# Narrower masked score columns for the first query tile and for single-block tiles: `whole` and `score_cuts`

A Trainium2 kernel in raw Bass, reviewed for correctness before it was run.

## The reference

~~~python
import numpy as np
import jax
import jax.numpy as jnp
def _softmax(x, axis=-1):
    return jax.nn.softmax(x, axis=axis)
def _gelu(x):
    return jax.nn.gelu(x, approximate=True)
def _silu(x):
    return jax.nn.silu(x)
def _sigmoid(x):
    return jax.nn.sigmoid(x)
def _layernorm(x, axis=-1, eps=1e-05):
    m = jnp.mean(x, axis=axis, keepdims=True)
    v = jnp.var(x, axis=axis, keepdims=True)
    return (x - m) / jnp.sqrt(v + eps)
def _scatter_add(tgt, idx, src, axis=0):
    return tgt.at[idx].add(src)
def _segment_sum(src, seg, n):
    return jax.ops.segment_sum(src, seg, n)
kernel_name = 'mk_prb_d1_jaxref_r4_6cadab'
def setup_inputs(seed: int=0):
    np.random.seed(seed)
    _w = jnp.asarray
    def _L0_attn_setup():
        import jax, jax.numpy as jnp
        import numpy as np
        HIDDEN = 512
        N_HEAD = 16
        N_KV_HEAD = 8
        Q_LORA = 192
        KV_LORA = 128
        ROPE_DIM = 64
        NOPE_DIM = 128
        V_DIM = 128
        ROPE_BASE = 10000.0
        EPS = 1e-06
        SCALE = (NOPE_DIM + ROPE_DIM) ** (-0.5)
        def rms_norm(x, w):
            var = jnp.mean(jnp.square(x), axis=-1, keepdims=True)
            return x * jax.lax.rsqrt(var + EPS) * w
        def rotate_half(x):
            x1, x2 = jnp.split(x, 2, axis=-1)
            return jnp.concatenate([-x2, x1], axis=-1)
        def rope_cos_sin(seq_len, dtype=jnp.float32):
            inv_freq = 1.0 / ROPE_BASE ** (jnp.arange(0, ROPE_DIM, 2, dtype=jnp.float32) / ROPE_DIM)
            pos = jnp.arange(seq_len, dtype=jnp.float32)
            freqs = jnp.outer(pos, inv_freq)
            emb = jnp.concatenate([freqs, freqs], axis=-1)
            return (jnp.cos(emb).astype(dtype), jnp.sin(emb).astype(dtype))
        key = jax.random.key(seed)
        ks = jax.random.split(key, 12)
        B, T = (2, 512)
        def w(k, shape):
            fan_in = shape[0]
            return jax.random.normal(k, shape, dtype=jnp.float32) * (1.0 / np.sqrt(fan_in))
        return {'x': jax.random.normal(ks[0], (B, T, HIDDEN), dtype=jnp.float32), 'Wq_down': w(ks[1], (HIDDEN, Q_LORA)), 'q_norm_w': jnp.ones((Q_LORA,), jnp.float32), 'Wq_up': w(ks[2], (Q_LORA, N_HEAD * NOPE_DIM)), 'Wq_pe': w(ks[3], (Q_LORA, N_HEAD * ROPE_DIM)), 'Wkv_down': w(ks[4], (HIDDEN, KV_LORA)), 'kv_norm_w': jnp.ones((KV_LORA,), jnp.float32), 'Wkv_up': w(ks[5], (KV_LORA, N_KV_HEAD * (V_DIM + V_DIM))), 'Wk_pe': w(ks[6], (HIDDEN, ROPE_DIM)), 'k_pe_norm_w': jnp.ones((ROPE_DIM,), jnp.float32), 'Wo': w(ks[7], (N_HEAD * V_DIM, HIDDEN))}
    _L0_attn_in = _L0_attn_setup()
    def _L0_ffn_setup():
        import jax, jax.numpy as jnp
        import numpy as np
        def ternary_quantize(t, threshold, scale):
            return jnp.where(t > threshold, scale, jnp.where(t < -threshold, -scale, 0.0)).astype(t.dtype)
        key = jax.random.key(seed)
        k1, k2, k3 = jax.random.split(key, 3)
        B, S, D = (4, 1024, 512)
        x = jax.random.normal(k1, (B, S, D), dtype=jnp.float32)
        weight = jax.random.normal(k2, (D, D), dtype=jnp.float32) * 0.02
        rram_variation = jax.random.normal(k3, (D, D), dtype=jnp.float32) * 0.05
        return {'x': x, 'weight': weight, 'rram_variation': rram_variation}
    _L0_ffn_in = _L0_ffn_setup()
    _d = {'L0_attn_x': _L0_attn_in['x'], 'L0_attn_Wq_down': _L0_attn_in['Wq_down'], 'L0_attn_q_norm_w': _L0_attn_in['q_norm_w'], 'L0_attn_Wq_up': _L0_attn_in['Wq_up'], 'L0_attn_Wq_pe': _L0_attn_in['Wq_pe'], 'L0_attn_Wkv_down': _L0_attn_in['Wkv_down'], 'L0_attn_kv_norm_w': _L0_attn_in['kv_norm_w'], 'L0_attn_Wkv_up': _L0_attn_in['Wkv_up'], 'L0_attn_Wk_pe': _L0_attn_in['Wk_pe'], 'L0_attn_k_pe_norm_w': _L0_attn_in['k_pe_norm_w'], 'L0_attn_Wo': _L0_attn_in['Wo'], 'L0_ffn_weight': _L0_ffn_in['weight'], 'L0_ffn_rram_variation': _L0_ffn_in['rram_variation']}
    _x0 = _d['L0_attn_x']
    _d['L0_attn_x'] = jax.random.normal(jax.random.fold_in(jax.random.key(seed), 1), (4, 1024, 512), dtype=_x0.dtype)
    del _x0
    return _d
def reference(L0_attn_x, L0_attn_Wq_down, L0_attn_q_norm_w, L0_attn_Wq_up, L0_attn_Wq_pe, L0_attn_Wkv_down, L0_attn_kv_norm_w, L0_attn_Wkv_up, L0_attn_Wk_pe, L0_attn_k_pe_norm_w, L0_attn_Wo, L0_ffn_weight, L0_ffn_rram_variation):
    def _L0_attn_ref(x, Wq_down, q_norm_w, Wq_up, Wq_pe, Wkv_down, kv_norm_w, Wkv_up, Wk_pe, k_pe_norm_w, Wo):
        import jax, jax.numpy as jnp
        import numpy as np
        HIDDEN = 512
        N_HEAD = 16
        N_KV_HEAD = 8
        Q_LORA = 192
        KV_LORA = 128
        ROPE_DIM = 64
        NOPE_DIM = 128
        V_DIM = 128
        ROPE_BASE = 10000.0
        EPS = 1e-06
        SCALE = (NOPE_DIM + ROPE_DIM) ** (-0.5)
        def rms_norm(x, w):
            var = jnp.mean(jnp.square(x), axis=-1, keepdims=True)
            return x * jax.lax.rsqrt(var + EPS) * w
        def rotate_half(x):
            x1, x2 = jnp.split(x, 2, axis=-1)
            return jnp.concatenate([-x2, x1], axis=-1)
        def rope_cos_sin(seq_len, dtype=jnp.float32):
            inv_freq = 1.0 / ROPE_BASE ** (jnp.arange(0, ROPE_DIM, 2, dtype=jnp.float32) / ROPE_DIM)
            pos = jnp.arange(seq_len, dtype=jnp.float32)
            freqs = jnp.outer(pos, inv_freq)
            emb = jnp.concatenate([freqs, freqs], axis=-1)
            return (jnp.cos(emb).astype(dtype), jnp.sin(emb).astype(dtype))
        B, T, C = x.shape
        c_Q = rms_norm(x @ Wq_down, q_norm_w)
        q_nop = (c_Q @ Wq_up).reshape(B, T, N_HEAD, NOPE_DIM)
        q_pe = (c_Q @ Wq_pe).reshape(B, T, N_HEAD, ROPE_DIM)
        c_KV = rms_norm(x @ Wkv_down, kv_norm_w)
        kv_up = c_KV @ Wkv_up
        k_nop, v = jnp.split(kv_up, 2, axis=-1)
        k_nop = k_nop.reshape(B, T, N_KV_HEAD, V_DIM)
        v = v.reshape(B, T, N_KV_HEAD, V_DIM)
        group = N_HEAD // N_KV_HEAD
        k_nop = jnp.repeat(k_nop, group, axis=2)
        v = jnp.repeat(v, group, axis=2)
        k_pe = rms_norm(x @ Wk_pe, k_pe_norm_w).reshape(B, T, 1, ROPE_DIM)
        q_nop = q_nop.transpose(0, 2, 1, 3)
        q_pe = q_pe.transpose(0, 2, 1, 3)
        k_nop = k_nop.transpose(0, 2, 1, 3)
        k_pe = k_pe.transpose(0, 2, 1, 3)
        v = v.transpose(0, 2, 1, 3)
        cos, sin = rope_cos_sin(T, x.dtype)
        cos = cos[None, None]
        sin = sin[None, None]
        q_pe = q_pe * cos + rotate_half(q_pe) * sin
        k_pe = k_pe * cos + rotate_half(k_pe) * sin
        k_pe = jnp.broadcast_to(k_pe, (B, N_HEAD, T, ROPE_DIM))
        q = jnp.concatenate([q_nop, q_pe], axis=-1)
        k = jnp.concatenate([k_nop, k_pe], axis=-1)
        scores = jnp.einsum('bhqd,bhkd->bhqk', q, k) * SCALE
        mask = jnp.tril(jnp.ones((T, T), dtype=bool))
        scores = jnp.where(mask[None, None], scores, jnp.finfo(scores.dtype).min)
        attn = jax.nn.softmax(scores, axis=-1)
        y = jnp.einsum('bhqk,bhkd->bhqd', attn, v)
        y = y.transpose(0, 2, 1, 3).reshape(B, T, N_HEAD * V_DIM)
        return y @ Wo
    def _L0_ffn_ref(x, weight, rram_variation):
        import jax, jax.numpy as jnp
        import numpy as np
        def ternary_quantize(t, threshold, scale):
            return jnp.where(t > threshold, scale, jnp.where(t < -threshold, -scale, 0.0)).astype(t.dtype)
        TH_X, SC_X = (0.33, 0.5)
        TH_W, SC_W = (0.2, 0.6)
        x_q = ternary_quantize(x, TH_X, SC_X)
        w_q = ternary_quantize(weight, TH_W, SC_W)
        w_rram = w_q + rram_variation
        return jnp.einsum('bsd,od->bso', x_q, w_rram)
    x = L0_attn_x
    xn = _layernorm(x, axis=-1)
    x = x + _L0_attn_ref(xn, L0_attn_Wq_down, L0_attn_q_norm_w, L0_attn_Wq_up, L0_attn_Wq_pe, L0_attn_Wkv_down, L0_attn_kv_norm_w, L0_attn_Wkv_up, L0_attn_Wk_pe, L0_attn_k_pe_norm_w, L0_attn_Wo) + _L0_ffn_ref(xn, L0_ffn_weight, L0_ffn_rram_variation)
    return x
_drawn_inputs = setup_inputs
def setup_inputs(seed=0):
    import zlib
    import numpy as np
    out = dict(_drawn_inputs(seed))
    spreads = {'L0_attn_q_norm_w': (1.0, 0.556),
     'L0_attn_kv_norm_w': (1.0, 0.2),
     'L0_attn_k_pe_norm_w': (1.0, 0.6)}
    factors = {}
    for name, (base, spread) in spreads.items():
        noise = np.random.default_rng([zlib.crc32(name.encode()), seed]).standard_normal(out[name].shape)
        drawn = base * np.exp(spread * noise) if base else spread * noise
        out[name] = jnp.asarray(drawn.astype(out[name].dtype))
    for name, factor in factors.items():
        out[name] = (out[name] * factor).astype(out[name].dtype)
    return out
~~~

## The kernel before

This version passed the check below.

Parts that the change does not touch are left out, as marked.

~~~python
from contextlib import ExitStack
import numpy as np
import concourse.bass as bass
from concourse import mybir
F32 = mybir.dt.float32
F16 = mybir.dt.float16
I32 = mybir.dt.int32
ALU = mybir.AluOpType
ACT = mybir.ActivationFunctionType
AX_X = mybir.AxisListType.X
NB, NT, NG = 4, 8, 4
T = NB * NT
N = NB * NT * NG
AHI, BHI, ALO, BLO = range(4)
WMA, WMB, WQA, WQB, WIN = 0, 1024, 1536, 2048, 2304
FSLOTS, RING, AHEAD = 4, 16, 2
LEAD, XSLOTS = 3, 5
SCALE = float(192) ** -0.5
LN_EPS = 1e-5
RMS_EPS = 1e-6
TINY = 1e-30
EXPONENT = 0x7F800000
def tile_order():
    order = [(b, i) for b in range(NB) for i in range(NT)]
    def key(tile):
        b, i = tile
        return NT * b + (i - 2.5 if b and i < 3 else i)
    return sorted(order, key=key)
ORDER = tile_order()
LAST_OF = [max(t for t in range(T) if ORDER[t][0] == b) for b in range(NB)]
def where(n):
    return (*ORDER[n // NG], n % NG)
JBASE = [0]
for _n in range(N):
    JBASE.append(JBASE[-1] + where(_n)[1] + 1)
def sections(n):
    both = n + 2 * AHEAD < N
    return both and where(n + AHEAD)[1] >= 2 and not late(n), both
def halved(n, p):
    return wide(where(n)[1]) or sections(n - AHEAD)[p]
def quarter(n, q):
    k = where(n)[1] + (not sections(n)[1])
    return range(-(-k * q // 4), -(-k * (q + 1) // 4))
def turned_places():
    at, over = [], []
    for n in range(N):
        k = where(n)[1] + 1
        def last(x):
            return max((p for p in range(n) if at[p] < x + k and x < at[p] + where(p)[1] + 1), default=-1)
        x = min((0, RING - k, *(range(0, RING - k + 1, k) if 3 * k <= RING else ())), key=last)
        over.append(last(x) if last(x) >= 0 else None)
        at.append(x)
    return at, over
FT_AT, FT_OVER = turned_places()
def turned_at(m, n, lo, hi):
    return m.FTL[:, lo:hi] if n == N - 1 else m.FT[:, FT_AT[n] * 1024 + lo:FT_AT[n] * 1024 + hi]
def turn_groups():
    groups = []
    for n in range(N):
        k = where(n)[1] + 1
        size = 4 if k <= 2 else 2 if k <= 4 else 1
        groups += [range(4 * n + h, 4 * n + h + size) for h in range(0, 4, size)]
    return groups
GROUPS = turn_groups()
GROUP_OF = {u: z for z, us in enumerate(GROUPS) for u in us}
def parts_place(u):
    z = GROUP_OF[u]
    return z % FSLOTS, z, (u - GROUPS[z][0]) * 256 * (where(u // 4)[1] + 1)
def whole(n):
    return n < 2 * NG or n + 2 * AHEAD >= N
def side(u):
    return u % 4 // 2
def blocks_wide(u):
    return 128 * (where(u // 4)[1] + 1)
def columns(u):
    return blocks_wide(u) - (64 if side(u) == 0 and not whole(u // 4) else 0)
def mask_end(u):
    return 1088 if side(u) == 0 and whole(u // 4) else 1024
def score_cuts(u):
    off, w = (128 if where(u // 4)[1] == 4 else 0), max(128, columns(u))
    cut = min(512 - off, w)
    return off, [(0, cut)] + ([(cut, w)] if w > cut else [])
def wide(i):
    return i >= 4
def early(n):
    return wide(where(n)[1]) and (n == N - 1 or not wide(where(n + 1)[1]))
def late(n):
    return early(n) and n < N - 1
def soon(n):
    return sections(n)[1] and not wide(where(n)[1])
def joined(n):
    return soon(n) or follows(n)
def follows(n):
    return n + AHEAD < N - 1 and early(n + AHEAD)
def key_slot(b, i):
    return b % 2 * NT + i
def rows(dram, t):
    b, i = ORDER[t]
    return dram[b, i * 128:i * 128 + 128, :]
class Engine:
    def __init__(self, eng):
        self.eng, self.met = eng, {}
    def wait_ge(self, sem, value):
        if value > self.met.get(id(sem), 0):
            self.eng.wait_ge(sem, value)
            self.met[id(sem)] = value
class Memory:
    def __init__(self, ctx, nc):
        self.nc = nc
        start = at = (nc.sbuf_base + 31) // 32 * 32
        self.place = {}
        def own(name, shape, dt=F32):
            nonlocal at
            self.place[name] = at
            t = self.over(name, name, 0, shape, dt)
            n = 2 if dt == F16 else 4
            for k in shape[1:]:
                n *= k
            at += n
            return t
        self.mask = own("mask", [128, 1088])
        self.rope = own("rope", [128, NT, 2, 64])
        self.WM = own("WM", [128, NG, WIN], F16)
        self.WO = own("WO", [128, NG, 2, 2048], F16)
        self.K = own("K", [128, 4, 2048], F16)
        self.V = own("V", [128, 2 * NT, 2, 128], F16)
        self.C = own("C", [128, 2, 4, 128], F16)
        self.wdh = own("wdh", [128, 4, 384], F16)
        self.wdl = own("wdl", [128, 4, 384], F16)
        self.wfh = own("wfh", [128, 4, 512], F16)
        self.wfl = own("wfl", [128, 4, 512], F16)
        self.X = own("X", [128, XSLOTS, 512])
        self.XN = own("XN", [128, 512])
        self.XS = own("XS", [128, 3, 512], F16)
        self.XG = own("XG", [128, 512], F16)
        self.XT = own("XT", [128, 12, 128], F16)
        self.CR = own("CR", [128, 384])
        self.junk = own("junk", [128, 192])
        self.CC = own("CC", [128, 2, 2, 256], F16)
        self.KR = own("KR", [128, 4, 64])
        self.nwk = own("nwk", [128, 64])
        self.P = own("P", [128, 4, 1024])
        self.F = own("F", [128, FSLOTS, 2048], F16)
        self.FT = own("FT", [128, RING * 1024], F16)
        self.Q = own("Q", [128, 2, 2, 768], F16)
        self.QS = own("QS", [128, 2, 1536], F16)
        self.R1 = own("R1", [128, 4, 64])
        self.R2 = own("R2", [128, 4, 64])
        self.YH = own("YH", [128, 2, 512], F16)
        self.YL = own("YL", [128, 2, 512], F16)
        self.small = own("small", [128, 512])
        over = self.over
        self.wd = over("wd", "WM", 1152, [128, 4, 384])
        self.tern = over("tern", "WO", 0, [128, 4, 512], F16)
        self.fw = over("fw", "WO", 2048, [128, 4, 512])
        self.fr = over("fr", "WO", 4096, [128, 4, 512])
        self.tv = over("tv", "V", 1024, [128, NG, 256])
        self.ua = over("ua", "P", 0, [128, 2048])
        self.ub = over("ub", "P", 2048, [128, 2048])
        self.pa = over("pa", "F", 0, [128, 4, 256])
        self.pbw = over("pbw", "F", 1024, [128, 4, 256])
        self.kv = over("kv", "F", 2048, [128, 2, 1024])
        self.wo = over("wo", "FT", 0, [128, 16, 512])
        self.tq = [[over(f"tq{j}{x}", "K", 1024 * (2 * j + x) + 512, [128, 512]) for x in range(2)] for j in range(2)]
        self.tk = [over(f"tk{j}", "X", 2048 + 256 * j, [128, 256]) for j in range(2)]
        self.JK = over("JK", "QS", 0, [128, 2048], F16)
        self.JO = over("JO", "P", 0, [128, 2048], F16)
        self.JB = over("JB", "WO", 6144, [128, 2048], F16)
        self.rows = over("rows", "WO", 7168, [1, 448])
        self.tmq = over("tmq", "QS", 1024, [128, 4, 256], F16)
        self.tmp = over("tmp", "YL", 0, [128, 512], F16)
        self.FTL = over("FTL", "WM", 0, [128, 8192], F16)
        self.XT0 = over("XT0", "mask", 0, [128, 4, 128], F16)
        self.ident = over("ident", "YH", 0, [128, 128])
        self.ones = over("ones", "YH", 128, [128, 128])
        at = 0
        def bit(name, shape, dt=F32):
            nonlocal at
            t = over(name, "small", at, shape, dt)
            n = 1
            for k in shape[1:]:
                n *= k
            at += -(-n // 8) * 8
            return t
        self.eps = bit("eps", [128, 2])
        self.ST = bit("ST", [128, 6])
        self.MV = bit("MV", [128, 2])
        self.SM = bit("SM", [128, 5])
        self.NM = bit("NM", [128, 1])
        self.SS = bit("SS", [128, 3])
        self.RM = bit("RM", [128, 5, 3])
        self.nm = bit("nm", [128, 8])
        self.sm = bit("sm", [128, 8])
        self.sn = bit("sn", [128, 8])
        self.rc = bit("rc", [128, 8])
        self.SQ = bit("SQ", [128, 16])
        self.wq = bit("wq", [128, 2])
        self.wkv = bit("wkv", [128, 1])
        self.goal = bit("goal", [128, 8])
        self.G = bit("G", [128, 16])
        self.B = bit("B", [128, 8])
        self.bits = bit("bits", [128, 8])
        self.AL = bit("AL", [128, 8])
        self.IV = bit("IV", [128, 8])
        self.sq = bit("sq", [128, 2])
        self.sqp = bit("sqp", [128, 2])
        self.fsc = bit("fsc", [128, 1])
        self.neg = bit("neg", [128, 1])
        self.invo = bit("invo", [128, 1])
        assert at <= 512
        ctx.enter_context(nc.sbuf_tensor("map", [128, (self.place["small"] + 2048 - start) // 4], F32))
        banks = [ctx.enter_context(nc.psum_tensor(f"bank{i}", [128, 1024], F32)) for i in range(4)]
        self.pS, self.pY = banks[0:2], [banks[2][:, 0:512], banks[2][:, 512:1024]]
        self.pU, self.pO = banks[3][:, 0:512], banks[3][:, 512:1024]
        self.pW = [banks[0][:, 0:512], banks[0][:, 512:1024], banks[1][:, 0:512], banks[1][:, 512:1024]]
    def over(self, name, base, at, shape, dt=F32):
        return self.nc.alloc_sbuf_tensor_at(name, shape, dt, offset=self.place[base] + 4 * at)
class Sems:
    def __init__(self, ctx, nc):
        def sem(name):
            return ctx.enter_context(nc.semaphore(name))
        def sems(name, n):
            return [sem(f"{name}{i}") for i in range(n)]
        self.ld_ident, self.ld_norm, self.ld_down = sem("ld_ident"), sem("ld_norm"), sem("ld_down")
        self.ld_ffn, self.ld_rope = sem("ld_ffn"), sem("ld_rope")
        self.ld_ua, self.ld_pa, self.ld_kv, self.ld_wo = sem("ld_ua"), sem("ld_pa"), sem("ld_kv"), sems("ld_wo", 4)
        self.ld_ub, self.ld_pb, self.rows, self.zero = sem("ld_ub"), sem("ld_pb"), sem("rows"), sem("zero")
        self.ld_x, self.st_o, self.xt_in = sems("ld_x", XSLOTS), sem("st_o"), sem("xt_in")
        self.c_in, self.k_in, self.v_in = sem("c_in"), sem("k_in"), sem("v_in")
        self.const, self.wqs, self.nwq = sem("const"), sem("wqs"), sem("nwq")
        self.wd_sq, self.f_sq, self.q_sq, self.b_sq, self.o_sq, self.kp_sq = (
            sem("wd_sq"), sem("f_sq"), sem("q_sq"), sem("b_sq"), sem("o_sq"), sem("kp_sq"))
        self.norms, self.scale, self.sc, self.sco = sem("norms"), sem("scale"), sem("sc"), sem("sco")
        self.wdh, self.wdl = sem("wdh"), sem("wdl")
        self.tern = sem("tern")
        self.ft, self.wfh, self.wfl = sem("ft"), sem("wfh"), sem("wfl")
        self.st, self.bn, self.ln, self.rms = sem("st"), sem("bn"), sem("ln"), sem("rms")
        self.lnr, self.rmr, self.rs = sem("lnr"), sem("rmr"), sem("rs")
        self.xn, self.xh, self.xl, self.xg, self.xq = sem("xn"), sem("xh"), sem("xl"), sem("xg"), sem("xq")
        self.dm, self.fm, self.cr, self.od, self.ss = sem("dm"), sem("fm"), sem("cr"), sem("od"), sem("ss")
        self.ch, self.cl, self.k0, self.kr, self.kp, self.kh, self.kl = (
            sem("ch"), sem("cl"), sem("k0"), sem("kr"), sem("kp"), sem("kh"), sem("kl"))
        self.kvs, self.wt, self.we, self.wk, self.wm, self.wom = (
            sem("kvs"), sem("wt"), sem("we"), sem("wk"), sem("wm"), sem("wom"))
        self.wph, self.wpl, self.wrh, self.wrl, self.woh, self.wol = (
            sem("wph"), sem("wpl"), sem("wrh"), sem("wrl"), sem("woh"), sem("wol"))
        self.upe, self.up, self.ropeq, self.ropea = sem("upe"), sem("up"), sem("ropeq"), sem("ropea")
        self.qh, self.ql, self.ph, self.pl = sem("qh"), sem("ql"), sem("ph"), sem("pl")
        self.q_in = [sems("q_first", 2), sems("q_second", 2)]
        self.s, self.mk, self.ex, self.sm, self.rc, self.fh, self.fl = (
            sem("s"), sem("mk"), sem("ex"), sem("sm"), sem("rc"), sem("fh"), sem("fl"))
        self.ft_in = sems("ft_in", FSLOTS)
        self.pv, self.yh, self.yl, self.c, self.acc = sem("pv"), sem("yh"), sem("yl"), sem("c"), sem("acc")
def fold_order():
    turns, products = [[(k, x) for x in range(3)] for k in range(NG)], [[(k, 3), (k, 4)] for k in range(NG)]
    order = turns[0] + turns[1] + products[0] + turns[2] + products[1] + turns[3] + products[2] + products[3]
    return order + [("f", c) for c in range(4)]
FOLDS = fold_order()
FOLD_NO = {u: z for z, u in enumerate(FOLDS)}
def fold_bank(m, *user):
    return m.pW[FOLD_NO[user] % 4]
def fold_ready(s, *user):
    k, x = FOLDS[max(FOLD_NO[user] - 4, 0)]
    if FOLD_NO[user] < 4:
        return s.const, 1
    return ((s.we, 2 * k + x + 1), (s.we, 2 * k + x + 1), (s.wk, k + 1), (s.wpl, 2 * k + x - 2), (s.wpl, 2 * k + x - 2))[x]
def output_bank(m, o):
    return (m.pW[1], m.pW[3], m.pY[0], m.pY[1])[o % 4]
def rotated_bank(m, n):
    return (m.pO if n < NG else m.pU)[:, 0:256]
def rotated_parts(m, n):
    flat = m.QS[:, n % 2, 1024:1536]
    hi = bass.AP(flat.tensor, flat.offset, [flat.ap[0], [320, 2], [128, 2], [1, 64]])
    lo = bass.AP(flat.tensor, flat.offset + 64, [flat.ap[0], [192, 2], [128, 2], [1, 64]])
    return hi, lo
def query_weights(m, n, h):
    a, g = divmod(h, 2)
    Q = m.Q[:, n % 2, a, :]
    return [Q[:, 256 * x + 128 * g:256 * x + 128 * g + 128] for x in range(3)]
def by_sides(turned):
# ... lines 281 to 283 left out
class TensorTiles:
# ... lines 285 to 301 left out
    def ffn(self, t, bank):
# ... lines 303 to 307 left out
        for c in range(4):
            x = m.XT[:, 8 + c, :] if t else m.XT0[:, c, :]
            e.eng.matmul(bank, x, m.wfh[:, c, :], start=(c == 0), stop=False)
            op = e.eng.matmul(bank, x, m.wfl[:, c, :], start=False, stop=(c == 3))
        op.then_inc(s.fm, 1)
        self.ffns = t + 1
class TensorQueries:
# ... lines 315 to 326 left out
    def up(self, n, begun=False):
# ... lines 328 to 330 left out
        W = m.WM[:, g, :]
# ... lines 332 to 338 left out
    def up_pe_ready(self, n):
# ... lines 340 to 346 left out
        elif n:
            e.wait_ge(s.ropeq, n)
        else:
            e.wait_ge(s.sc, 1)
    def up_pe_half(self, n):
# ... lines 352 to 462 left out
def tensor_attention(e, m, s, tiles, queries):
# ... lines 464 to 473 left out
    def score(n, h):
        b, i, g = where(n)
        u = 4 * n + h
        off, cuts = score_cuts(u)
        base = key_slot(b, 0) * 128
        qh, ql, qp = query_weights(m, n, h)
        e.wait_ge(s.q_in[h // 2][n % 2], 16 * (n // 2 + 1))
        e.wait_ge(s.k_in, 16 * (n // NG + 1))
        if u >= 2:
            e.wait_ge(s.mk, u - 1)
        else:
            e.wait_ge(s.wfl, 4)
        for lo, hi in cuts:
            o, keys = m.pS[u % 2][:, off + lo:off + hi], slice(base + lo, base + hi)
            e.eng.matmul(o, qh, m.K[:, AHI, keys], start=True, stop=False)
            e.eng.matmul(o, qh, m.K[:, ALO, keys], start=False, stop=False)
# ... lines 490 to 493 left out
    def pair(n, p):
        b, i, g = where(n)
        off, cuts = score_cuts(4 * n + 2 * p)
        base, K = key_slot(b, 0) * 128, m.K
        e.wait_ge(s.q_in[p][n % 2], 16 * (n // 2 + 1))
        e.wait_ge(s.k_in, 16 * (n // NG + 1))
        for h in (2 * p, 2 * p + 1):
# ... lines 501 to 503 left out
            for lo, hi in cuts:
                o, keys = m.pS[u % 2][:, off + lo:off + hi], slice(base + lo, base + hi)
                e.eng.matmul(o, qh, K[:, AHI, keys], start=True, stop=False)
                e.eng.matmul(o, qh, K[:, ALO, keys], start=False, stop=False)
# ... lines 508 to 513 left out
        if halved(n, p):
            for lo, hi in cuts:
                for h, top in ((2 * p, 0), (2 * p + 1, 64)):
                    o, keys = m.pS[h % 2][:, off + lo:off + hi], slice(base + lo, base + hi)
                    qp = query_weights(m, n, h)[2]
                    op = e.eng.matmul(o, qp[top:top + 64], K[top:top + 64, BLO, keys], start=False, stop=True)
# ... lines 520 to 522 left out
    def weigh_ready(n):
# ... lines 524 to 528 left out
        if n:
            e.wait_ge(s.cr, downs)
            e.wait_ge(s.od, ffns)
        else:
            e.wait_ge(s.wol, 16)
    def weighed(n, j, lo, hi):
        b, i, g = where(n)
        ft = turned_at(m, n, 0, 1024 * (i + 1)).rearrange("p (h c q) -> p h c q", h=4, q=128)
        V = m.V[:, key_slot(b, j), :, :]
# ... lines 538 to 546 left out
    def diagonal_half(n, first, start=False):
        o, vh, vl, hi, lo = weighed(n, where(n)[1], 0, 2)
        if start:
            weigh_ready(n)
        if first:
            e.eng.matmul(o, vh[0:64], hi[0:64], start=start, stop=False)
        else:
            e.eng.matmul(o, vh[0:64], lo[0:64], start=start, stop=False)
            e.eng.matmul(o, vl[0:64], hi[0:64], start=False, stop=False)
    def diagonal_rest(n, first, stop=False):
        o, vh, vl, hi, lo = weighed(n, where(n)[1], 2, 4)
        if first:
            op = e.eng.matmul(o, vh, hi, start=False, stop=stop)
        else:
            e.eng.matmul(o, vh, lo, start=False, stop=False)
            op = e.eng.matmul(o, vl, hi, start=False, stop=stop)
        return op
    def weigh_pair(p):
        n = N - 1
        b, i, g = where(n)
        for z in (GROUP_OF[4 * n + p], GROUP_OF[4 * n + p + 2]):
            e.wait_ge(s.ft_in[z % FSLOTS], 16 * (z // FSLOTS + 1))
# ... lines 569 to 571 left out
        for j in range(i + 1):
            V = m.V[:, key_slot(b, j), :, :]
# ... lines 574 to 577 left out
    def combine(n, p):
        b, i, g = where(n)
        e.wait_ge(s.yl, n + 1 + (p if n == N - 1 else 0))
        if g == 0 and p == 0:
            e.wait_ge(s.wol, 16)
            if n:
                e.wait_ge(s.acc, n // NG)
            else:
                e.wait_ge(s.cr, 3)
        W = m.WO[:, g, :, :]
# ... lines 588 to 602 left out
    for n in range(N - 1):
        t, g = divmod(n, NG)
        first, second = sections(n)
        k = where(n)[1] + (not second)
        done = 0
        downs, ffns = tiles.downs, tiles.ffns
        for q in range(4):
# ... lines 610 to 625 left out
            for j in quarter(n, q):
                done += 1
                weigh(n, j, not first and j == 0, done == k and (q >= 2 or not second))
            if q == 0 and n + 2 * AHEAD < N and not late(n):
                queries.up_pe(n + 2 * AHEAD, first)
            if q == 1 and (g == 3 and t + LEAD < T or g == 0 and t + LEAD - 1 < T):
                e.wait_ge(s.yl, n)
                e.wait_ge(s.wol, 16)
                if g:
                    tiles.down(t + LEAD, m.pY[(n + 1) % 2])
                else:
                    tiles.ffn(t + LEAD - 1, m.pY[(n + 1) % 2])
            if q == 2 and n + 2 * AHEAD < N:
# ... lines 639 to 649 left out
class ScalarTiles:
# ... lines 651 to 691 left out
    def squares(self, t):
# ... lines 693 to 696 left out
        for j, (lo, hi) in enumerate(((0, 192), (192, 320), (320, 384))):
            if t or j:
                e.wait_ge(s.ss, 3 * t + j)
            e.eng.activation(m.junk[:, 0:hi - lo], m.CR[:, lo:hi], ACT.Square, scale=float(hi - lo) ** -0.5,
# ... lines 701 to 727 left out
def scalar_prologue(e, m, s, A, tiles, queries):
# ... lines 729 to 748 left out
    def products_out(k):
        W = m.WM[:, k, :]
# ... lines 751 to 836 left out
def scalar_attention(e, m, s, A, out, tiles, queries):
    def copy(dst, src, scale=1.0):
        return e.eng.activation(dst, src, ACT.Copy, scale=scale)
    def exponent(u):
        w = columns(u)
        e.wait_ge(s.mk, u + 1)
        e.eng.activation(m.P[:, u % 4, 0:w], m.P[:, u % 4, 0:w], ACT.Exp, bias=m.nm[:, u % 8:u % 8 + 1], scale=-1.0,
                         accum_out=m.sm[:, u % 8:u % 8 + 1]).then_inc(s.ex, 1)
    def scaled_hi(u):
        w = columns(u)
        slot, z, at = parts_place(u)
        e.wait_ge(s.rc, u + 1)
# ... lines 849 to 934 left out
class VectorTiles:
# ... lines 936 to 1004 left out
    def ffn_out(self, t, bank):
# ... lines 1006 to 1008 left out
        X = m.X[:, t % XSLOTS, :]
        e.eng.scalar_tensor_tensor(out=X, in0=bank, scalar=m.IV[:, 2:3], in1=X,
                                   op0=ALU.mult, op1=ALU.add).then_inc(s.od, 1)
class VectorQueries:
    def __init__(self, e, m, s):
        self.e, self.m, self.s = e, m, s
    def rotate(self, n):
        e, m, s = self.e, self.m, self.s
        i = where(n)[1]
        src = rotated_bank(m, n).rearrange("p (h d) -> p h d", h=4)
        def tab(a, lo, hi):
# ... lines 1020 to 1030 left out
def vector_prologue(e, m, s, tiles, queries):
# ... lines 1032 to 1055 left out
    def feed_forward(x):
        e.wait_ge(s.ld_ffn, 32)
        if x == 1:
            e.wait_ge(s.tern, 1)
            e.eng.scalar_tensor_tensor(out=m.fw[:, :, :], in0=m.fw[:, :, :], scalar=0.2, in1=m.tern[:, :, :],
                                       op0=ALU.is_gt, op1=ALU.subtract).then_inc(s.tern, 1)
        else:
            e.wait_ge(s.tern, 2)
            e.eng.scalar_tensor_tensor(out=m.fr[:, :, :], in0=m.fw[:, :, :], scalar=0.6, in1=m.fr[:, :, :],
                                       op0=ALU.mult, op1=ALU.add).then_inc(s.tern, 1)
    def b_squares(src, col):
        w = src.shape[1] * (src.shape[2] if len(src.shape) == 3 else 1)
        junk = m.JB[0:64, 0:w].rearrange("p (a n) -> p a n", a=src.shape[1]) if len(src.shape) == 3 else m.JB[0:64, 0:w]
        e.wait_ge(s.wqs, 1)
        link(e.eng.scalar_tensor_tensor(out=junk, in0=src, scalar=m.wq[0:64, 1:2], in1=src, op0=ALU.mult, op1=ALU.mult,
# ... lines 1071 to 1080 left out
    def products_lo(k):
        W = m.WM[:, k, :]
# ... lines 1083 to 1175 left out
    e.wait_ge(s.norms, 4)
    link(e.eng.tensor_reduce(m.B[:, 4:5], m.pO[:, 8:12], AX_X, ALU.max))
    settle()
    half(m.G[:, 11:12], m.B[:, 4:5])
# ... lines 1180 to 1185 left out
def vector_attention(e, m, s, tiles, queries):
    def maximum(u):
        w, end = columns(u), mask_end(u)
        off, _ = score_cuts(u)
        e.wait_ge(s.s, u + 1)
        if u >= 4:
            e.wait_ge(s.fl, u - 3)
        if u >= 8:
            e.wait_ge(s.ex, u - 7)
        e.eng.tensor_tensor_reduce(out=m.P[:, u % 4, 0:w], in0=m.pS[u % 2][:, off:off + w], in1=m.mask[:, end - w:end],
                                   scale=m.neg[:, :], scalar=3.0e38, op0=ALU.add, op1=ALU.min,
                                   accum_out=m.nm[:, u % 8:u % 8 + 1]).then_inc(s.mk, 1)
# ... lines 1198 to 1202 left out
    def scaled_lo(u):
        w, lo = columns(u), blocks_wide(u)
        slot, _, at = parts_place(u)
        e.wait_ge(s.fh, u + 1)
# ... lines 1207 to 1218 left out
    def accumulate(t):
        X = m.X[:, t % XSLOTS, :]
# ... lines 1221 to 1224 left out
    def accumulate_half(k):
        X = m.X[:, (T - 1) % XSLOTS, 256 * k:256 * k + 256]
# ... lines 1227 to 1230 left out
    def outputs_lo(o):
        k, h = divmod(o, 4)
        W = m.WO[:, k, :, 512 * h:512 * h + 512]
# ... lines 1234 to 1258 left out
    for n in range(N):
        t, g = divmod(n, NG)
        broad = n + AHEAD < N and wide(where(n + AHEAD)[1])
        first = broad or g <= 1
        for p in range(2):
            u = 4 * (n + AHEAD) + 2 * p
# ... lines 1265 to 1296 left out
            if u < 4 * N and early(u // 4):
# ... lines 1298 to 1300 left out
                scaled_lo(u + 1)
            if t + LEAD - 1 < T and (g, p) == (0, 0 if t else 1):
                tiles.rms(t + LEAD - 1)
            if t + LEAD - 1 < T and (g, p) == ((0, 1) if t else (1, 0)):
                tiles.parts_lo(t + LEAD - 1)
            if t + LEAD + 1 < T and (g, p) == (3, 1):
# ... lines 1307 to 1395 left out
def gpsimd_attention(e, m, s, tiles, queries):
# ... lines 1397 to 1404 left out
    for n in range(N):
        t, g = divmod(n, NG)
        for p in range(2):
# ... lines 1408 to 1411 left out
            if n + 2 * AHEAD < N:
                if p == 0:
                    queries.rotated(n + 2 * AHEAD)
                else:
                    queries.rotated_lo(n + 2 * AHEAD)
            if t + LEAD - 1 < T:
# ... lines 1418 to 1423 left out
class SyncTiles:
    def __init__(self, e, m, s):
        self.e, self.m, self.s = e, m, s
    def turn_x(self, t):
# ... lines 1428 to 1431 left out
        if t:
# ... lines 1433 to 1435 left out
            e.eng.dma_start_transpose(out=m.XT[:, :, :], in_=m.XS[:, :, :].rearrange("p a n -> p (a n)")).then_inc(s.xt_in, 16)
        else:
            e.eng.dma_start_transpose(out=m.XT[:, 0:8, :], in_=m.XS[:, 0:2, :].rearrange("p a n -> p (a n)")).then_inc(
                s.xt_in, 16)
# ... lines 1440 to 1483 left out
def sync_attention(e, m, s, tiles, outputs):
# ... lines 1485 to 1494 left out
    def turn_probabilities(u):
# ... lines 1496 to 1498 left out
        n, h = divmod(GROUPS[z][0], 4)
        w = 128 * (where(n)[1] + 1)
        at, end = h * 2 * w, end + 2 * w
        e.wait_ge(s.fh, u + 1)
# ... lines 1503 to 1571 left out
_INS = {"x": "L0_attn_x", "Wq_down": "L0_attn_Wq_down", "q_norm": "L0_attn_q_norm_w", "Wq_up": "L0_attn_Wq_up",
# ... lines 1573 to 1575 left out
def constants():
# ... lines 1577 to 1580 left out
    k = np.arange(128)
    mask = np.where(k[None, :] > k[:, None], np.float32(-3.0e38), np.float32(0)).astype(np.float32)
    return {"ident": np.eye(128, dtype=np.float32), "rope": np.ascontiguousarray(rope), "mask": mask}
def kernel(**inputs):
# ... lines 1585 to 1591 left out
    for k, a in named.items():
        arrays[f"in_{k}"] = a
        aps[k] = nc.dram_tensor(f"in_{k}", a.shape, _mybir.dt.from_np(a.dtype), kind="ExternalInput").ap()
    out = nc.dram_tensor("out_0", (4, 1024, 512), F32, kind="ExternalOutput").ap()
# ... lines 1596 to 1599 left out
~~~

## The change

Units on side 0 hold the first 64 queries of a tile, so the last 64 keys of the diagonal block are always masked for them. The change stops treating the first tile as whole, so its side-0 units compute, exponentiate and split 64 columns instead of 128. The second tile stays whole and still writes every column of the four `F` slots. `score_cuts` also drops its 128-column floor, so side-0 units of every non-whole single-block tile issue 64-column score matmuls.

~~~diff
--- before.py
+++ after.py
@@ -66,9 +66,9 @@
 def parts_place(u):
     z = GROUP_OF[u]
     return z % FSLOTS, z, (u - GROUPS[z][0]) * 256 * (where(u // 4)[1] + 1)
 def whole(n):
-    return n < 2 * NG or n + 2 * AHEAD >= N
+    return NG <= n < 2 * NG or n + 2 * AHEAD >= N
 def side(u):
     return u % 4 // 2
 def blocks_wide(u):
     return 128 * (where(u // 4)[1] + 1)
@@ -76,9 +76,9 @@
     return blocks_wide(u) - (64 if side(u) == 0 and not whole(u // 4) else 0)
 def mask_end(u):
     return 1088 if side(u) == 0 and whole(u // 4) else 1024
 def score_cuts(u):
-    off, w = (128 if where(u // 4)[1] == 4 else 0), max(128, columns(u))
+    off, w = (128 if where(u // 4)[1] == 4 else 0), columns(u)
     cut = min(512 - off, w)
     return off, [(0, cut)] + ([(cut, w)] if w > cut else [])
 def wide(i):
     return i >= 4
~~~

## The check

The check is the build for the chip, then a run in the instruction-level simulator with its race detector on. The run must end, and the outputs must be finite and agree with the reference within bounds. The ways it can end:

A. it passes
B. a data race: two accesses to the same memory (SBUF, PSUM or DRAM) that nothing orders, a PSUM bank conflict among them
C. a semaphore race: a wait that different increments can meet, or an increment or clear that is not ordered with a wait and can change what the wait sees
D. deadlock or hang: instructions wait on each other for ever, whether the build finds the cycle, the simulator stops, or the run times out
E. NaN or inf turns up in an output or on the way
F. wrong values: finite, but they differ from the reference by more than the check allows
G. a read of memory that was never written or still holds another tile's data, or an access out of bounds
H. the build refuses the kernel: no space, an operand or instruction that the hardware rules do not allow, or a check of the builder such as low-precision accumulation
I. the chip stops the program with an error

## The review, before the run

**What changes in numbers.** `whole(n)` was true for n = 0..7 and 124..127. It is now true for 4..7 and 124..127. For n = 0..3 (b=0, i=0), side-0 units go from `columns` = 128 to 64, and `mask_end` from 1088 to 1024. Without the floor, `score_cuts` also shrinks from 128 to 64 for the side-0 units of the other i = 0 tiles. Every other unit already has at least 128 columns.

**Scores and PSUM.** With off = 0 and w = 64 there is one cut, (0, 64), so the matmul chain has the same shape and `s.s` should count the same. `maximum` reads `m.pS[u % 2][:, off:off + w]` with w = 64, exactly what was written. `pair` takes its cuts from unit 2p, and both of its units are on one side. The row halves write `pS[h % 2]`, which are different banks. Safe.

**Mask.** Side 0 now reads columns 960..1023, the 64-wide triangle that later non-whole tiles already use. `XT0` overlays only mask words 0..255. Safe.

**P and the sums.** `exponent` reads and accumulates over 0:w, all freshly written by `maximum`. The dropped columns contributed zero. Safe.

**Weighing.** For n = 0..3, `sections(n)[1]` is true, so `quarter` gives no full blocks and the diagonal goes through the half path. `diagonal_half` reads `hi[0:64]` and `lo[0:64]` for units 0 and 1. `diagonal_rest` reads all 128 rows, but only for units 2 and 3, which are fully written. Rows 64..127 of units 0 and 1 never reach the PE. The values should be right, as they already are for n = 24, which has the same sections and i = 0.

**F and the transposing DMA.** This is the place that deserves the least trust. For k = 1 the group size is 4, so n = 0..3 use slots 0..3, and each unit owns 256 columns (128 high, 128 low). `turn_probabilities` uses `w = 128 * (where(n)[1] + 1)` and `2 * w` per unit. That width does not depend on `columns`, so the DMA still reads all 1024 columns.

If the split copies use `columns(u)`, as their visible heads show, columns 64..127, 192..255, 320..383 and 448..511 of each slot are not written by tile 0. Before the change they were.

What lies there is prologue data: `pa` covers slot 0, `pbw` slot 1 and `kv` slots 2 and 3, all float32. Read as float16, the low half of a float32 weight has an all-ones exponent about once in 32, which is inf or NaN. `pbw` belongs to the 64-row B part (`b_squares` works on partitions 0:64). Its partitions 64..127 may never have been written, and the simulator fills such bytes with NaN.

Keeping n = 4..7 whole cleans the slots only after tile 0 has been transposed. For finiteness, the first tile was the one that mattered. In tile 1 the side-0 gaps lie inside columns 0..1023, which a whole tile 0 had already filled. No visible line clears `F` between the prologue and its first use. If the simulator tests what the transpose moves, it stops there. If it tests only compute operands and outputs, the garbage is harmless.

**Ordering.** The neighbouring columns of the same prologue tensors were already overwritten under existing waits. The sync queue waits on `s.fh`, and presumably `s.fl`, before the transpose. A new race is unlikely. No semaphore target or trip count changes, so deadlock is unlikely.

**Build.** A 64-column moving operand is legal, and no address or space changes.

Chances: A 36, B 3, C 1, D 1, E 46, F 3, G 8, H 1, I 1.

Forecast: E.

## The result

The version read memory that it had not written, or went out of bounds.

~~~text
RuntimeError: Attempt to read data for sbuf tensor F_71 (id: 28) accessed memory that's potentially conflicting with
  - pa_87 (line 217, 
~~~

## The repair

A later version passed the same check. Against the failing version:

~~~diff
--- before.py
+++ after.py
@@ -61,19 +61,19 @@
         size = 4 if k <= 2 else 2 if k <= 4 else 1
         groups += [range(4 * n + h, 4 * n + h + size) for h in range(0, 4, size)]
     return groups
 GROUPS = turn_groups()
 GROUP_OF = {u: z for z, us in enumerate(GROUPS) for u in us}
 def parts_place(u):
     z = GROUP_OF[u]
     return z % FSLOTS, z, (u - GROUPS[z][0]) * 256 * (where(u // 4)[1] + 1)
 def whole(n):
-    return NG <= n < 2 * NG or n + 2 * AHEAD >= N
+    return n < 2 * NG or n + 2 * AHEAD >= N
 def side(u):
     return u % 4 // 2
 def blocks_wide(u):
     return 128 * (where(u // 4)[1] + 1)
 def columns(u):
     return blocks_wide(u) - (64 if side(u) == 0 and not whole(u // 4) else 0)
 def mask_end(u):
     return 1088 if side(u) == 0 and whole(u // 4) else 1024
 def score_cuts(u):
~~~

## Why

The fault is the new first term in `return NG <= n < 2 * NG or n + 2 * AHEAD >= N`. For n = 0..3 (tile b = 0, i = 0) `whole` becomes false, so `columns(u)` for the side-0 units (units 0 and 1 of each n) falls from 128 to 64.

`F` shares its memory with prologue tensors. Each of its four slots is 2048 float16, or 1024 words. `self.pa = over("pa", "F", 0, [128, 4, 256])` also takes 1024 words, so it is exactly slot 0. `pbw` is slot 1, and `kv` is slots 2 and 3. These bytes pass to `F` only as `F` writes them.

For i = 0 the group size is 4, so n = 0 forms group z = 0 in slot 0. `parts_place` gives each unit 256 columns. The high parts start at 0. The low parts start at 128, since `scaled_lo` takes `w, lo = columns(u), blocks_wide(u)`. With w = 64, units 0 and 1 leave float16 columns 64..127, 192..255, 320..383 and 448..511 unwritten. Units 2 and 3 still write all of theirs.

The sync queue's transpose does not follow `columns`. It uses `w = 128 * (where(n)[1] + 1)` and `end + 2 * w`, so group 0 spans 4 × 256 = 1024 columns, gaps included. This is the first use of slot 0, so the gaps still belong to `pa`. That is the message: a read of `F` meets bytes of `pa`. Keeping n = 4..7 whole does not help, because group 4 returns to slot 0 only afterwards.

The message as printed names tensors, not the reading instruction, and the lines that issue the transpose are left out. The transpose is nevertheless the visible read whose width ignores `columns`.

The repair restores `return n < 2 * NG or n + 2 * AHEAD >= N` and nothing else. Tile 0 then writes, in every slot, all 1024 columns that its transposes move, before they run. The masked columns come from the 1088-wide mask again. As this is the only difference between the failing version and the passing one, that line decides.

The repair cures the read itself: every byte the transpose moves has been written through `F`. The output values were probably not at stake. After the transpose the gaps become rows 64..127 of units 0 and 1. `diagonal_half` reads `hi[0:64]` and `lo[0:64]`, and `diagonal_rest` takes units 2 and 3 only. Later non-whole tiles also leave gaps, but there the old content is `F`'s own, and versions with those gaps pass.

Removing `max(128, ...)` from `score_cuts` has nothing to do with the failure. It stays in the passing version, where i = 0 tiles from n = 24 on still have 64-column side-0 units.

Not settled: whether any gap byte would have reached an output, since parts of the weighing code are left out. Also open is whether tile 1 needs to be whole. With tile 0 whole, its side-0 gaps fall inside columns 0..1023, already written, so `whole` for n < NG alone might pass (not run).

## On a chip

Probably only the checker objects: on the printed lines the stale prologue bytes (`pa`, `pbw`, `kv`) would be transposed into rows 64..127 of units 0 and 1, which no printed matmul reads. This rests on the code, part of which is left out; no run on a chip is shown.

## The review in hindsight

The review named the cause: the transpose width "does not depend on `columns`", the four gap ranges, `pa` under slot 0, and whole n = 4..7 coming too late. It chose E and gave G only 8.

The wrong step was to judge the stale bytes by value: "Read as float16, the low half of a float32 weight has an all-ones exponent about once in 32, which is inf or NaN." That assumes the read is allowed and only its result is inspected. `pa` and `F` are separate tensors placed over one another by `over("pa", "F", 0, ...)`, so a read through `F` of bytes last written through `pa` is refused whatever they hold.

The order of groups settled the rest before any run. Group z = 0 uses slot 0, which is entirely `pa`, so the ownership fault comes before the possibly unwritten part of `pbw` in slot 1.

The review's own finding that these rows "never reach the PE" left a NaN no visible road to an output, so E rested on the simulator testing for NaN in what the transpose itself moves.

Its clearance of the `score_cuts` change was right, as the repaired version keeps that line.

## What to carry to other kernels

When a change narrows what a producer writes, list every consumer whose width comes from another formula, above all DMAs that move whole blocks, and check who wrote the difference. Where buffers share memory with prologue tensors, do this above all for the first trip over each slot. On later trips the old bytes may be the buffer's own, which this simulator let through here, but whether anything uses them still has to be checked. If the gap still belongs to another SBUF tensor, expect the simulator to refuse a DMA's read of it, whatever the bytes hold and even if nothing uses the result.
